# A change to a kernel

A Trainium2 kernel in raw Bass. Each change is traced through the code before it is run; then its result is given, and at the end why.

## The inputs

From the reference program:

~~~python
kernel_name = 'mk_gnn_preln_d4_gnn_r16_9e0f8b'
~~~

The reference program's inputs, by name, type and shape:

~~~text
x: float32 [6250, 96]
src: int32 [100000]
dst: int32 [100000]
L0_gnn_qW: float32 [96, 96]
L0_gnn_kW: float32 [96, 96]
L0_gnn_vW: float32 [96, 96]
L1_gnn_W: float32 [96, 96]
L1_gnn_b: float32 [96]
L3_gnn_W1: float32 [96, 96]
L3_gnn_b1: float32 [96]
L3_gnn_W2: float32 [96, 96]
L3_gnn_b2: float32 [96]
~~~

## The kernel

This version passes the check below. Parts that the changes do not touch are left out, as marked.

~~~python
from contextlib import ExitStack
import concourse.bass as bass
from concourse import mybir
ALU = mybir.AluOpType
ACT = mybir.ActivationFunctionType
AX = mybir.AxisListType
F32, F16, BF16, F8 = mybir.dt.float32, mybir.dt.float16, mybir.dt.bfloat16, mybir.dt.float8e4
I32, U16, U8 = mybir.dt.int32, mybir.dt.uint16, mybir.dt.uint8
P = 128
NODES, EDGES, D, HEADS = 6250, 100000, 96, 4
DH = D // HEADS
TILES = -(-NODES // P)
LAST = NODES - (TILES - 1) * P
GROUP = 2 * P
GROUPS = -(-NODES // GROUP)
WIDE = GROUPS * GROUP
PAIRS = (TILES + 1) // 2
BTILES = 2 * PAIRS
RUN = 36
TWOS_RUN = RUN // 2
EVEN = TILES // 4 * 4
CAP = P * RUN
SCAN = 125
COLS = EDGES // SCAN
STRIDE = 16
CHUNK = 5
CHUNKS = GROUPS // CHUNK
CP = 2 * CHUNKS
HIGH_D, LOW_D = 8, 16
FIRST_D = 64
EARLY = (CHUNKS - 1) * CHUNK
TURN = (6, BTILES // 2)
BANK = 4
UP = -(-GROUPS // BANK)
HOMES = 5
AV = D + HEADS + 1
RING = 7
BODIES = TILES // RING
# ... lines 39 to 48 left out
STEPS, ALPHA, BETA = 10, 0.1, 0.9
# ... lines 50 to 52 left out
        self.sem = k.top.enter_context(k.nc.semaphore(name))
        self.base = start
# ... lines 55 to 57 left out
    def at(self, n):
        return self.base + n
class Again(Sig):
    def __init__(self, k, old, n):
        self.sem, self.base = old.sem, n
        k.sigs.append(self)
class Beat(Sig):
    def __init__(self, k, name, per, primed=True):
        super().__init__(k, name, per if primed else 0)
        self.per = per
    def at(self, X, e):
        return X * self.per + (e + 1 + self.base)
class Kernel:
# ... lines 71 to 73 left out
    def sig(self, name, start=0):
        return Sig(self, name, start)
    def buf(self, ctx, name, shape, dt):
        return ctx.enter_context(self.nc.sbuf_tensor(name, shape, dt))
    def bank(self, ctx, name, dt=F32):
# ... lines 79 to 92 left out
    k.x_zero, k.dall_in, k.x_in, k.params_in = (k.sig(x) for x in ("x_zero", "dall_in", "x_in", "params_in"))
    k.below, k.first_ps, k.first, k.edges_in = (k.sig(x) for x in ("below", "first_ps", "first", "edges_in"))
    k.ln_x, k.ln_sum, k.ln_mean, k.ln_cen, k.ln_sq, k.ln_var, k.ln_vare, k.ln_std, k.ln_rstd, k.ln_h = (
        k.sig(x) for x in ("ln_x", "ln_sum", "ln_mean", "ln_cen", "ln_sq", "ln_var", "ln_vare", "ln_std", "ln_rstd",
                           "ln_h"))
    k.lin_tr, k.lin_copied, k.lin_mm, k.lin_out = (k.sig(x) for x in ("lin_tr", "lin_copied", "lin_mm", "lin_out"))
    k.x_plus, k.q_unit, k.q_unit_ps, k.q_root, k.q_scaled, k.q_per, k.q_hi, k.q_lo = (
        k.sig(x) for x in ("x_plus", "q_unit", "q_unit_ps", "q_root", "q_scaled", "q_per", "q_hi", "q_lo"))
# ... lines 101 to 104 left out
    k.bt, k.val, k.counted, k.before, k.same, k.prod, k.ranked, k.rank, k.hot_r, k.placed, k.slots_out = (
        k.sig(x) for x in ("bt", "val", "counted", "before", "same", "prod", "ranked", "rank", "hot_r", "placed",
                           "slots_out"))
# ... lines 108 to 110 left out
    k.most_s, k.most_ps, k.verdict = (k.sig(x) for x in ("most_s", "most_ps", "verdict"))
def constants_and_loads(k, x_in, dst_in, ws):
# ... lines 113 to 136 left out
    def scalar():
# ... lines 138 to 140 left out
        for i, w in enumerate((qw, kw, vw)):
            a.dma_start(k.wq[:, i * D:(i + 1) * D], w).then_inc(k.params_in.sem, 16)
        for b_, w, bias in zip(k.wl, (w1, w31, w32), (b1, b31, b32)):
            a.dma_start(b_[0:D, :], w).then_inc(k.params_in.sem, 16)
            a.dma_start(b_[D:D + 1, :], bias.rearrange("(a n) -> a n", a=1)).then_inc(k.params_in.sem, 16)
    gpsimd(), vector(), scalar(), sync()
def load_edges(k, src_in, dst_in):
    v, a, pe, pool, sp = k.v, k.a, k.pe, k.pool, k.sp
    with ExitStack() as ctx:
# ... lines 150 to 153 left out
        first = k.buf(ctx, "first", [1, GROUPS], I32)
# ... lines 155 to 158 left out
        def gpsimd():
            pool.iota(bound[:], [[GROUP, GROUPS]], base=0, channel_multiplier=0,
                      allow_small_or_imprecise_dtypes=True).then_inc(k.bound_in.sem, 1)
            for b in range(BODIES):
                pool.wait_ge(k.ln_h.sem, k.ln_h.at(b + 1))
# ... lines 164 to 189 left out
        def load(eng, g, buf_, arr):
            at = eng.value_load(first[0:1, g:g + 1], min_val=0, max_val=EDGES - CAP)
            eng.dma_start(buf_[:, g, :], arr[bass.ds(at, CAP)].rearrange("(p r) -> p r", p=P)).then_inc(k.edges_in.sem, 16)
# ... lines 193 to 209 left out
        for e in (v, a, pe, pool, sp):
            e.wait_ge(k.edges_in.sem, k.edges_in.at(32 * GROUPS))
            e.wait_ge(k.ln_h.sem, k.ln_h.at(0))
class Norm:
# ... lines 214 to 242 left out
    def shrink(self, b):
        k, v, t = self.k, self.k.v, tiles_of(b)
        v.wait_ge(k.ln_rstd.sem, k.ln_rstd.at(b + 1))
        v.scalar_tensor_tensor(k.H[:, t, :], k.H[:, t, :], 0.0, over(self.rstd[:, t], D),
                               ALU.max, ALU.mult).then_inc(k.ln_h.sem, 1)
    def scale(self, b):
# ... lines 249 to 252 left out
        v.scalar_tensor_tensor(k.H[:, t, :], k.H[:, t, :], 0.0, over(self.rstd[:, t], D),
                               ALU.max, ALU.mult).then_inc(k.ln_h.sem, 1)
# ... lines 255 to 278 left out
        self.k, self.src, self.w, self.cols, self.finish = k, src, w, cols, finish
# ... lines 280 to 342 left out
class Folded:
    PARTS = ((0, 4), (4, RING))
    def __init__(self, k, bank, src, w, ready, finish, second=None):
        self.k, self.bank, self.src, self.w, self.ready, self.finish = k, bank, src, w, ready, finish
# ... lines 347 to 400 left out
class Projection:
# ... lines 402 to 425 left out
    def units(self):
# ... lines 427 to 446 left out
        pool.memset(k.kv[:, TILES:BTILES, :, :], 0.0).then_inc(k.kv_zero.sem, 1)
# ... lines 448 to 477 left out
    def high(self, g):
        k, a = self.k, self.k.a
        a.wait_ge(k.lin_mm.sem, k.lin_mm.at(g + 1))
        for of, hi, _ in self.places(g):
# ... lines 482 to 486 left out
        for of, hi, lo in self.places(g):
# ... lines 488 to 497 left out
def load_slot_rows(k, tile, e):
    g0 = (e % CHUNKS) * CHUNK
    part, g0 = (0, g0) if g0 < EARLY else (1, g0 - EARLY)
    src = k.rows_d[part][tile, g0:g0 + CHUNK, :, :].rearrange("g i e -> (g i e)")
    k.sp.dma_start(k.rows[:, e % HOMES, :, :, :].rearrange("p g i e -> p (g i e)"),
                   src.partition_broadcast(P)).then_inc(k.rows_in[e % HOMES].sem, 16)
def bucket_edges(k, projection):
    v, a, pe, pool, sp = k.v, k.a, k.pe, k.pool, k.sp
    with ExitStack() as ctx:
        of_rows = k.rows[:].rearrange("p h c i e -> p (h c i e)")
        ti, valid, rel = (of_rows[:, 2 * i * GROUPS * RUN:2 * (i + 1) * GROUPS * RUN].bitcast(dt).rearrange(
            "p (g r) -> p g r", r=RUN) for i, dt in enumerate((I32, F32, F32)))
        base = k.buf(ctx, "base", [P, GROUPS], F32)
        tiles01 = k.buf(ctx, "tiles01", [P, 2, GROUPS, 2 * RUN], BF16)
        tile0, tile_odd = tiles01[:, 0, :, :], tiles01[:, 1, :, :]
        code = k.buf(ctx, "code", [P, GROUPS, RUN], U16)
        number_2 = k.buf(ctx, "number_2", [P, TILES, 2], BF16)
        count0_2 = k.buf(ctx, "count0_2", [P, P, 2], BF16)
        bt = [k.buf(ctx, f"bt{i}", [P, TWOS_RUN, TILES, 2], BF16) for i in range(2)]
        vals = [k.buf(ctx, f"vals{i}", [P, TWOS_RUN, TILES, 2], BF16) for i in range(2)]
        prod = k.buf(ctx, "prodb", [P, TWOS_RUN, TILES, 2], BF16)
        prod2 = k.buf(ctx, "prod2", [P, TWOS_RUN, EVEN // 2, 2], BF16)
        half = TWOS_RUN // 2
        near = [k.buf(ctx, f"near{i}", [P, 2, half, RUN], BF16) for i in range(2)]
        far = [k.buf(ctx, f"far{i}", [P, 2, half, TWOS_RUN], BF16) for i in range(2)]
        before = [k.buf(ctx, f"before{i}", [P, TILES, 2], BF16) for i in range(2)]
        rank = k.buf(ctx, "rankb", [P, RUN], BF16)
        onerank = k.buf(ctx, "onerank", [P, TWOS_RUN, P, 2], BF16)
        placed = k.buf(ctx, "placed", [P, BTILES, GROUPS], BF16)
        parts = ((0, EARLY), (EARLY, GROUPS))
        rows16 = [k.buf(ctx, f"rows16_{h}", [P, 2, BTILES, g1 - g0], F16) for h, (g0, g1) in enumerate(parts)]
# ... lines 529 to 535 left out
        half_d, lower = (spare[:, (2 + i) * GROUPS * RUN:(3 + i) * GROUPS * RUN].bitcast(I32).rearrange(
            "p (g r) -> p g r", r=RUN) for i in range(2))
        pc = k.bank(ctx, "pc2")
        pt = [pc[:].bitcast(F16), projection.turned[:].bitcast(F16)]
        n_early = 2 * -(-BTILES // TURN[0])
        pr = k.bank(ctx, "rank_ps")
        pp = [k.bank(ctx, f"pp{i}") for i in range(2)]
        po = k.bank(ctx, "po")
        third = RUN // 3
        tile1 = tile0[:, :, RUN:]
        def in_twos(row, n):
            return row.rearrange("p (a t) -> p a t", t=2).unsqueeze(2).to_broadcast([P, TWOS_RUN, n, 2])
        def of_group(t, g):
            return in_twos(t[:, g, :], TILES)
        def moved(g, row, first, n):
            of = tiles01[:, :, g, 0:RUN]
            return bass.AP(of.tensor, of.offset + 2 * row + first, [of.ap[0], of.ap[1], [2, half], [1, n]])
        def vector():
            projection.squares()
            v.tensor_scalar(count0_2[:], over(k.count1[:], 2), 1.0, None, ALU.subtract)
            v.tensor_copy(number_2[:], over(k.count1[:, 0:TILES], 2))
            v.tensor_copy(identh[:], k.ident[:])
            v.memset(placed[:, TILES:BTILES, :], 0.0)
            v.wait_ge(k.base1.sem, k.base1.at(2))
            v.tensor_tensor(rel, k.ed[:], over(base[:], RUN), ALU.subtract).then_inc(k.prepared.sem, 1)
# ... lines 561 to 564 left out
            v.tensor_scalar(valid, rel, float(GROUP - 1), None, ALU.is_le).then_inc(k.prepared.sem, 1)
# ... lines 566 to 572 left out
            v.scalar_tensor_tensor(tile1, ti, 1.0, valid, ALU.add, ALU.mult).then_inc(k.prepared.sem, 1)
            v.scalar_tensor_tensor(lower, lower, float(FIRST_D * P), k.es[:], ALU.add, ALU.add).then_inc(k.prepared.sem, 1)
            v.wait_ge(k.prepared.sem, k.prepared.at(7))
            v.tensor_copy(tile_odd[:, :, 0:2 * RUN - 1], tile0[:, :, 1:2 * RUN]).then_inc(k.prepared.sem, 1)
# ... lines 577 to 595 left out
        def decode(h):
            of = slice(*parts[h])
            v.wait_ge(k.slots_out.sem, k.slots_out.at(parts[h][1]))
# ... lines 599 to 611 left out
        def planes(h):
            of = slice(*parts[h])
            bits = placed[:, :, of].bitcast(U16)
# ... lines 615 to 621 left out
        def vector_count(g):
# ... lines 623 to 625 left out
                v.wait_ge(k.val.sem, k.val.at(g - 1))
                v.wait_ge(k.prod.sem, k.prod.at(2 * (g - 1)))
            v.tensor_tensor(bt[i][:], number_2[:].unsqueeze(1).to_broadcast([P, TWOS_RUN, TILES, 2]), of_group(tile1, g),
                            ALU.is_equal).then_inc(k.bt.sem, 1)
            if g >= 2:
                v.wait_ge(k.ranked.sem, k.ranked.at(g - 1))
            for to, row, first, n in ((near[i], half, 0, RUN), (far[i], 0, TWOS_RUN, TWOS_RUN)):
                v.tensor_tensor(to[:], tile1[:, g, first:].unsqueeze(1).unsqueeze(1).to_broadcast([P, 2, half, n]),
                                moved(g, row, first, n), ALU.is_equal).then_inc(k.same.sem, 1)
            v.wait_ge(k.bt.sem, k.bt.at(g + 1))
            if g >= 2:
                v.wait_ge(k.placed.sem, k.placed.at(g - 1))
            v.tensor_tensor(vals[i][:], bt[i][:], of_group(code[:].bitcast(BF16), g), ALU.mult).then_inc(k.val.sem, 1)
        def vector_before(g):
            v.wait_ge(k.before.sem, k.before.at(g + 1))
# ... lines 641 to 643 left out
            v.tensor_tensor(prod[:], bt[g % 2][:], before[g % 2][:].unsqueeze(1).to_broadcast([P, TWOS_RUN, TILES, 2]),
# ... lines 645 to 647 left out
        def vector_place(g):
            v.wait_ge(k.rank.sem, k.rank.at(g + 1))
            if g:
                v.wait_ge(k.placed.sem, k.placed.at(g))
            ranks = in_twos(rank[:], P)
            for r0 in range(0, TWOS_RUN, third // 2):
                v.tensor_tensor(onerank[:, r0:r0 + third // 2, :, :],
                                count0_2[:].unsqueeze(1).to_broadcast([P, third // 2, P, 2]),
                                ranks[:, r0:r0 + third // 2, :, :], ALU.is_equal).then_inc(k.hot_r.sem, 1)
        def gpsimd():
            pool.iota(base[:], [[GROUP, GROUPS]], base=0, channel_multiplier=0,
                      allow_small_or_imprecise_dtypes=True).then_inc(k.base1.sem, 1)
            pool.memset(tile0, 0.0).then_inc(k.base1.sem, 1)
        def tensor():
            for turn in range(GROUPS + 1):
# ... lines 663 to 679 left out
        def turn_rows(h, n, at):
            t0 = n // 2 * TURN[h]
            rows = flat(rows16[h][:, n % 2, t0:min(t0 + TURN[h], BTILES), :])
            pe.transpose(pt[h][0:rows.shape[1], at * P:(at + 1) * P], rows, identh[:]).then_inc(k.rows_t.sem, 1)
# ... lines 684 to 695 left out
        def tensor_count(g):
# ... lines 697 to 699 left out
            for r in range(RUN):
                t = pe.matmul(pp[g % 2][:, 0:TILES], k.tri[:], bt[g % 2][:, r // 2, :, r % 2], start=r == 0, stop=r == RUN - 1)
            t.then_inc(k.counted.sem, 1)
        def tensor_rank(g):
            i = g % 2
            to = pr[:, 0:RUN].rearrange("p (a t) -> p a t", t=2)
            parts = [(near[i][:, odd, j, :], pr[:, 0:RUN]) for odd in range(2) for j in range(half)]
            parts += [(far[i][:, odd, j, :], pr[:, TWOS_RUN:RUN]) for odd in range(2) for j in range(half)]
            parts += [(prod[:, :, j, :], to) for j in range(EVEN, TILES)] + [(prod2[:, :, j, :], to) for j in range(EVEN // 2)]
            pe.wait_ge(k.same.sem, k.same.at(2 * g + 2))
            pe.wait_ge(k.prod.sem, k.prod.at(2 * g + 2))
            if g:
                pe.wait_ge(k.rank.sem, k.rank.at(g))
            for n, (part, place_of) in enumerate(parts):
                t = pe.matmul(place_of, k.identb[:], part, start=n == 0, stop=n == len(parts) - 1)
            t.then_inc(k.ranked.sem, 1)
        def tensor_place(g):
            pe.wait_ge(k.val.sem, k.val.at(g + 1))
            if g:
                pe.wait_ge(k.slots_out.sem, k.slots_out.at(g))
            for r in range(RUN):
                if r % third == 0:
                    pe.wait_ge(k.hot_r.sem, k.hot_r.at(3 * g + r // third + 1))
                t = pe.matmul(po[:, 0:TILES], onerank[:, r // 2, :, r % 2], vals[g % 2][:, r // 2, :, r % 2],
                              start=r == 0, stop=r == RUN - 1)
            t.then_inc(k.placed.sem, 1)
        def scalar():
            for turn in range(GROUPS + 1):
                g = turn - 1
                if turn:
                    a.wait_ge(k.ranked.sem, k.ranked.at(g + 1))
                    if g:
                        a.wait_ge(k.hot_r.sem, k.hot_r.at(3 * g))
                    a.activation(rank[:], pr[:, 0:RUN], ACT.Copy).then_inc(k.rank.sem, 1)
# ... lines 734 to 741 left out
                if turn:
                    a.wait_ge(k.placed.sem, k.placed.at(g + 1))
                    a.activation(placed[:, 0:TILES, g:g + 1], po[:, 0:TILES].unsqueeze(2), ACT.Copy).then_inc(k.slots_out.sem, 1)
# ... lines 745 to 751 left out
        def spread(h, n0, n1):
            to = k.rows_d[h].rearrange("(x t) g i e -> i (t g) x e", t=TURN[h])
            m = min(TURN[h], BTILES - n0 // 2 * TURN[h]) * (parts[h][1] - parts[h][0])
            of = k.slot_rows[0:m, h * n_early + n0:h * n_early + n1, :].rearrange("p (x i) e -> p i x e", i=2)
            for i in range(2):
                sp.dma_start(to[i][0:m, n0 // 2:n1 // 2, :], of[:, i, :, :]).then_inc(k.rows_out[h].sem, 16)
# ... lines 758 to 773 left out
def attention_signals(k):
# ... lines 775 to 778 left out
        Beat(k, f"at_{x}", CP) for x in ("queried", "scored", "summed_qk", "clipped", "exped"))
    k.taken, k.kv_out = Beat(k, "at_taken", 3 * CP), Beat(k, "at_kv_out", 3 * CP)
    k.slots_s, k.high_d, k.parts_d = (Beat(k, f"at_{x}", n) for x, n in (("slots_s", 2), ("high_d", 2), ("parts_d", 4)))
    k.weighted, k.summed = Beat(k, "at_weighted", CP), Beat(k, "at_summed", CP)
    k.q_in, k.denom, k.inverse, k.normed = (Beat(k, f"at_{x}", 2) for x in ("q_in", "denom", "inverse", "normed"))
    k.ratio, k.totalled, k.degreed = (Beat(k, f"at_{x}", 2) for x in ("ratio", "totalled", "degreed"))
    k.added, k.added2 = k.sig("added"), k.sig("added2")
    k.row_out, k.col_out = ([Beat(k, f"at_{x}{b}", n) for b in range(2)] for x, n in (("row_out", 16 * CHUNKS + 16), ("col_out", 16)))
    k.out_c = Beat(k, "at_out_c", 2 * UP)
    k.av_set = k.sig("av_set")
def attention_and_adjacency(k, ctx):
    v, a, pe, pool, sp = k.v, k.a, k.pe, k.pool, k.sp
    rows = [k.rows[:, i, :, :, :] for i in range(HOMES)]
# ... lines 792 to 800 left out
    kv = [k.buf(ctx, f"kvs{i}", [P, CHUNK, 2 * D], F32) for i in range(2)]
# ... lines 802 to 806 left out
    row = [k.buf(ctx, f"row_{i}", [P, GROUPS, P], U16) for i in range(2)]
    col = [k.buf(ctx, f"col_{i}", [P, GROUPS, P], U16) for i in range(2)]
    rowsum = k.rowsum
    pr = k.bank(ctx, "pr")
# ... lines 811 to 829 left out
    def turn_counts(X, e):
# ... lines 831 to 837 left out
        sp.dma_start_transpose(col[b][:, g0:g1, :], flat(row[b][:, g0:g1, :])).then_inc(k.row_out[b].sem, 16)
    def store(X, b):
        sp.dma_start(k.c_d[2 * X + b, :, :], flat(row[b][:]).bitcast(U8)).then_inc(k.row_out[b].sem, 16)
# ... lines 841 to 844 left out
    def sync_step(X, c, first=False, chunks=CP):
# ... lines 846 to 859 left out
    def score(X, e):
# ... lines 861 to 865 left out
        v.tensor_tensor(qk[i][:].rearrange("p (g d) -> p g d", d=D), pq[i][:, 0:CHUNK * D].rearrange("p (g d) -> p g d", d=D),
                        kv[i][:, :, 0:D], ALU.mult).then_inc(k.scored.sem, 1)
# ... lines 868 to 885 left out
    def factors(X, e):
# ... lines 887 to 892 left out
        sixteen, half, place = (ss[b][:, i, :, :].unsqueeze(2) for i in range(1, 4))
        high = [P, GROUPS, HIGH_D, 2]
        low = [P, GROUPS, LOW_D // 2, 2]
        v.tensor_tensor(high_d[b][:], highs[:].unsqueeze(1).to_broadcast(high), sixteen.to_broadcast(high),
                        ALU.is_equal).then_inc(k.high_d.sem, 1)
        v.tensor_tensor(low_d[b][:], lows[:].unsqueeze(1).to_broadcast(low), place.to_broadcast(low),
                        ALU.is_equal).then_inc(k.parts_d.sem, 1)
        v.wait_ge(k.high_d.sem, k.high_d.at(X, b))
        v.tensor_tensor(high_d[b][:], high_d[b][:], half.to_broadcast(high), ALU.mult).then_inc(k.parts_d.sem, 1)
    def one_hots(X, e):
# ... lines 903 to 907 left out
        v.tensor_tensor(hs[i][:], k.count1[:].rearrange("p (a t) -> p a t", t=2).unsqueeze(1).to_broadcast(row_of),
                        ss[b][:, 0, g, :].unsqueeze(2).to_broadcast(row_of), ALU.is_equal).then_inc(k.hot.sem, 1)
        v.wait_ge(k.parts_d.sem, k.parts_d.at(X, 2 * b + 1))
        both = [P, CHUNK, HIGH_D, LOW_D // 2, 2]
        v.tensor_tensor(hd[i][:], high_d[b][:, g, :, :].unsqueeze(3).to_broadcast(both),
                        low_d[b][:, g, :, :].unsqueeze(2).to_broadcast(both), ALU.mult).then_inc(k.hot_d.sem, 1)
# ... lines 914 to 916 left out
    def vector_step(X, c, first=False, chunks=CP):
# ... lines 918 to 941 left out
    def denominate(X, b):
# ... lines 943 to 947 left out
        pool.tensor_copy(k.odeg[:, bass.ds(2 * X + b, 1)], sums[b][:, AV - 1:AV]).then_inc(k.degreed.sem, 1)
# ... lines 949 to 957 left out
    def gpsimd_step(X, c, first=False, chunks=CP):
# ... lines 959 to 1004 left out
    def build(X, e):
# ... lines 1006 to 1008 left out
        for g in range(CHUNK):
# ... lines 1010 to 1012 left out
            of, to = hs[i][:, g].rearrange("p a t -> p (a t)"), hd[i][:, g].rearrange("p a b t -> p (a b t)")
            pe.matmul(pc[u % 2][:, part * P:(part + 1) * P], of, to, start=True,
                      stop=True).then_inc(k.built.sem, 1)
    def tensor_step(X, c, first=False, chunks=CP):
# ... lines 1017 to 1023 left out
    def evacuate(X, e):
# ... lines 1025 to 1027 left out
        for u, g, count in units(e):
            a.wait_ge(k.built.sem, k.built.at(X, GROUPS * b + g + count - 1))
            k.settle(a)
            a.activation(flat(row[b][:, g:g + count, :]), pc[u % 2][:, 0:count * P], ACT.Copy,
                         accum_out=rowsum[:, bass.ds(X * (2 * UP) + u, 1)]).then_inc(k.out_c.sem, 1)
# ... lines 1033 to 1055 left out
    def copy_sums(X, e):
# ... lines 1057 to 1059 left out
        a.activation(sums[b][:], pr[:, 0:AV], ACT.Copy).then_inc(k.totalled.sem, 1)
    def scalar_step(X, c, first=False, chunks=CP):
# ... lines 1062 to 1086 left out
    def vector():
        for i in range(2):
            v.memset(wv[i][:, :, AV - 1:AV], 1.0).then_inc(k.av_set.sem, 1)
# ... lines 1090 to 1106 left out
    def scalar():
        paired(a, scalar_step, meanwhile=lambda: norm.square(0))
        a.wait_ge(k.ln_h.sem, k.ln_h.at(1))
# ... lines 1110 to 1116 left out
def add_rows(k, b):
    v, t, last = k.v, tiles_of(b), RING * b + RING - 1
    v.wait_ge(k.normed.sem, k.normed.at(last // 2, last % 2))
    v.tensor_tensor(k.X[:, t, :], k.X[:, t, :], k.R[:, t, :], ALU.add).then_inc(k.added.sem, 1)
    v.wait_ge(k.added.sem, k.added.at(b + 1))
# ... lines 1122 to 1124 left out
class Verdict:
    def __init__(self, k, bank):
        self.k, self.bank = k, bank
    def fullest(self):
# ... lines 1129 to 1132 left out
        v.tensor_scalar(k.filled[:], k.filled[:], float(EDGES), None, ALU.is_equal).then_inc(k.most_s.sem, 1)
# ... lines 1134 to 1146 left out
        pe.matmul(self.bank[0:1, 0:P], k.most[:], k.ident[:], start=True, stop=True).then_inc(k.most_ps.sem, 1)
    def judge(self):
        k, v, high = self.k, self.k.v, self.k.highest
        v.wait_ge(k.most_ps.sem, k.most_ps.at(1))
        v.tensor_reduce(high[:], self.bank[0:1, 0:P], AX.X, ALU.max).then_inc(k.verdict.sem, 1)
        v.wait_ge(k.verdict.sem, k.verdict.at(1))
        v.tensor_scalar(high[:], high[:], 0.5, None, ALU.is_le).then_inc(k.verdict.sem, 1)
        v.wait_ge(k.verdict.sem, k.verdict.at(2))
        v.tensor_tensor(k.fits[:], k.filled[:], high[:], ALU.mult).then_inc(k.verdict.sem, 1)
    def load(self):
        k = self.k
        for e in (k.v, k.a, k.pe, k.pool, k.sp):
            e.wait_ge(k.verdict.sem, k.verdict.at(3))
        return k.nc.values_load(k.fits[0:1, 0:1], min_val=0, max_val=1)
def dense_signals(k):
    k.ring_in = [k.sig(f"ring{r}") for r in range(RING)]
    k.used, k.free, k.done = k.sig("used", RING - 1), k.sig("free", RING), k.sig("done", RING)
    k.w2_set, k.unit_root, k.shrunk = (k.sig(x) for x in ("w2_set", "unit_root", "shrunk"))
    k.u_set, k.exps, k.prods, k.hi, k.res, k.lo, k.hi2, k.res2, k.lo2 = (
        k.sig(x) for x in ("u_set", "exps", "prods", "hi", "res", "lo", "hi2", "res2", "lo2"))
    k.low, k.sums, k.den_ok, k.inv, k.msg = (k.sig(x) for x in ("low", "sums", "den_ok", "inv", "msg"))
    k.agg = k.sig("agg", 1)
    k.deg0, k.deg_sqrt, k.deg_rec, k.deg_end = (k.sig(x) for x in ("deg0", "deg_sqrt", "deg_rec", "deg_end"))
    k.begun, k.part = k.sig("begun"), k.sig("part")
    k.z_sum, k.uf, k.u_hi, k.u_res, k.u_ready = (k.sig(x) for x in ("z_sum", "uf", "u_hi", "u_res", "u_ready"))
    k.ended, k.scaled = k.sig("ended"), k.sig("scaled")
    k.unit, k.unit_ps, k.per_unit = (k.sig(x) for x in ("unit", "unit_ps", "per_unit"))
    k.x_out = k.sig("x_out")
def edge_signals(k):
    k.e_all, k.e_in, k.e_ix, k.e_row = (k.sig(x) for x in ("e_all", "e_in", "e_ix", "e_row"))
    k.e_rel, k.e_hot = k.sig("e_rel", 1), k.sig("e_hot", 1)
    k.e_sum, k.e_acc = k.sig("e_sum", 1), k.sig("e_acc", 1)
    k.e_qk, k.e_score, k.e_clip, k.e_exp, k.e_pub, k.e_rows, k.e_zero = (
        Again(k, s, n) for s, n in ((k.bound_in, 1), (k.q_root, 1), (k.first_ps, 1), (k.q_unit_ps, 1), (k.dall_in, 16),
                                 (k.first, 2), (k.base1, 2)))
class Blocks:
    def __init__(self, k, ps, U, cols, verdict=None):
        self.k, self.ps, self.U, self.cols, self.verdict = k, ps, U, cols, verdict
    @staticmethod
    def load(k, i, r):
        p, odd = i % BODIES // 2, i % BODIES % 2
        g0 = RING * p + (BANK - 1) * odd
        src = k.c_d[r * RING:(r + 1) * RING, :, g0 * GROUP:(g0 + BANK) * GROUP]
        k.sp.dma_start(k.ring[r][:].rearrange("p (t e) -> p t e", t=RING),
                       src.rearrange("t p e -> p t e")).then_inc(k.ring_in[r].sem, 16)
    def loads(self, i, r0=0):
        k, sp = self.k, self.k.sp
        for r in range(r0, RING):
# ... lines 1195 to 1201 left out
    def products(self, i, u_last, folded):
        k, pe, odd = self.k, self.k.pe, i % BODIES % 2
        U, ready = self.U[i // BODIES], u_last[i // BODIES]
        for r in range(RING):
# ... lines 1206 to 1223 left out
            elif self.verdict and r == RING - 1:
                pe.wait_ge(k.verdict.sem, k.verdict.at(1))
# ... lines 1226 to 1242 left out
def softmax_dense(k, ps, bank, low, Y, Ua):
    v, a, pe = k.v, k.a, k.pe
    with ExitStack() as ctx:
        cols = 4 * D + 1
        U = low[:, 0:2 * TILES * cols].bitcast(F16).rearrange("p (t c) -> p t c", c=cols)
        verdict = Verdict(k, bank)
# ... lines 1249 to 1258 left out
        def vector():
# ... lines 1260 to 1280 left out
            for i in range(BODIES):
                v.wait_ge(k.agg.sem, k.agg.at(i))
                tiles = tiles_of(i)
                for h, (j0, j1) in enumerate(Folded.PARTS):
# ... lines 1285 to 1300 left out
                    v.scalar_tensor_tensor(num, num, 4.0, inverse, ALU.mult, ALU.mult).then_inc(k.msg.sem, 1)
                    v.wait_ge(k.msg.sem, k.msg.at(2 * n + 1))
                    v.tensor_tensor(num, num, eps, ALU.add).then_inc(k.msg.sem, 1)
                    v.wait_ge(k.msg.sem, k.msg.at(2 * n + 2))
# ... lines 1305 to 1332 left out
        def scalar():
            for b in range(BODIES):
                t = tiles_of(b)
                if b:
                    a.wait_ge(k.ln_h.sem, k.ln_h.at(b + 1))
# ... lines 1338 to 1445 left out
def begin(k, b):
    v, t = k.v, tiles_of(b)
    v.wait_ge(k.ln_h.sem, k.ln_h.at(b + 1))
# ... lines 1449 to 1486 left out
def appnp_and_convolutions(k, ctx, ps, bank, low, Ua, out):
    v, a, pe, sp = k.v, k.a, k.pe, k.sp
    half = TILES * D * 4
# ... lines 1490 to 1499 left out
    def loads(n):
        for r in range(RING):
            sp.wait_ge(k.done.sem, k.done.at(RING * n["at"] + r + 1 - RING))
# ... lines 1503 to 1506 left out
            pe.wait_ge(k.free.sem, k.free.at(RING * n["at"] + r + 1 - RING))
            pe.wait_ge(k.ring_in[r].sem, k.ring_in[r].at(16 * n["at"] + 16))
# ... lines 1509 to 1517 left out
    def rows(n):
# ... lines 1519 to 1544 left out
        def bodies(step, U, Un, first=0):
# ... lines 1546 to 1562 left out
    def last_rows():
        for n in last_numbers():
# ... lines 1565 to 1573 left out
            v.wait_ge(k.uf.sem, k.uf.at(RING * n["at"] + RING))
# ... lines 1575 to 1578 left out
            v.wait_ge(k.ln_h.sem, k.ln_h.at(b + 1))
# ... lines 1580 to 1626 left out
    def last_sums(i):
        for h, (j0, j1) in enumerate(Folded.PARTS):
# ... lines 1629 to 1633 left out
            v.tensor_tensor(z[:, of, :], z[:, of, :], under(unit.unit[:], j1 - j0), ALU.mult).then_inc(k.msg.sem, 1)
            v.wait_ge(k.msg.sem, k.msg.at(BODIES + h))
# ... lines 1636 to 1640 left out
    def vector():
        for i in range(both):
# ... lines 1643 to 1651 left out
            if second:
                v.tensor_tensor(z[:], z[:], under(unit.unit[:], RING), ALU.mult).then_inc(k.msg.sem, 1)
                v.wait_ge(k.msg.sem, k.msg.at(b + 1))
# ... lines 1655 to 1685 left out
    def store(i):
# ... lines 1687 to 1689 left out
        parts = Folded.PARTS if b == BODIES - 1 else ((0, RING),)
# ... lines 1691 to 1722 left out
class Edges:
    def __init__(self, k, ctx, src_in, dst_in):
        self.k = k
        self.src = k.buf(ctx, "e_src", [SCAN, COLS], I32)
        self.dst = k.buf(ctx, "e_dst", [SCAN, COLS], I32)
        self.ix = k.buf(ctx, "e_ixb", [SCAN, 2], I32)
# ... lines 1729 to 1731 left out
        self.row = k.buf(ctx, "e_rowb", [SCAN, 3 * D], F32)
        self.kv = k.buf(ctx, "e_kv", [SCAN, 3 * D], F32)
        self.msg = k.buf(ctx, "e_msg", [SCAN, 2 * D + 1], F32)
# ... lines 1735 to 1738 left out
        self.m_d = k.nc.dram_tensor("e_pairs", [TILES * P, 2 * D + 1], F32).ap()
        self.u_d = k.nc.dram_tensor("e_rows_d", [TILES * P, D], F32).ap()
        k.sp.dma_start(self.src[:], src_in.rearrange("(p e) -> p e", p=SCAN)).then_inc(k.e_in.sem, 16)
        k.sp.dma_start(self.dst[:], dst_in.rearrange("(p e) -> p e", p=SCAN)).then_inc(k.e_in.sem, 16)
        k.v.tensor_scalar(self.count0[:], k.count1[0:SCAN, 0:P], 1.0, None, ALU.subtract).then_inc(k.e_zero.sem, 1)
        for e in (k.v, k.pool):
            e.wait_ge(k.e_in.sem, k.e_in.at(32))
            e.wait_ge(k.e_zero.sem, k.e_zero.at(1))
        k.e_in.base += 32
        k.e_zero.base += 1
    def publish(self, table, rows):
        k = self.k
        k.e_rows.base += 1
        k.e_pub.base += 16
        k.sp.wait_ge(k.e_rows.sem, k.e_rows.at(0))
        k.sp.dma_start(table.rearrange("(k p) f -> p k f", p=P), rows).then_inc(k.e_pub.sem, 16)
        for e in (k.v, k.a, k.pool):
            e.wait_ge(k.e_pub.sem, k.e_pub.at(0))
    def sum(self, loads, key, width, attend=False):
        k = self.k
        v, a, pe, pool = k.v, k.a, k.pe, k.pool
        n = len(loads)
        def gpsimd():
            pool.wait_ge(k.e_zero.sem, k.e_zero.at(1))
            with pool.Fori(0, COLS) as e:
                pool.wait_ge(k.e_acc.sem, k.e_acc.at(TILES * e))
                k.settle(pool)
                for m, (table, index, into) in enumerate(loads):
                    pool.tensor_copy(self.ix[:, m:m + 1], index[:, bass.ds(e, 1)]).then_inc(k.e_ix.sem, 1)
                    pool.wait_ge(k.e_ix.sem, k.e_ix.at(n * e + m + 1))
                    k.settle(pool)
                    pool.indirect_dma_start(into, None, table, bass.IndirectOffsetOnAxis(
                        ap=self.ix[:, m:m + 1], axis=0)).then_inc(k.e_row.sem, 16)
        def attention(e):
            q, key_rows, val = self.row[:, 0:D], self.kv[:, D:2 * D], self.kv[:, 2 * D:3 * D]
            v.tensor_tensor(self.msg[:, 0:D], q, key_rows, ALU.mult).then_inc(k.e_qk.sem, 1)
            v.wait_ge(k.e_qk.sem, k.e_qk.at(e + 1))
            v.tensor_reduce(self.sc[:], self.msg[:, 0:D].rearrange("p (h d) -> p h d", d=DH), AX.X,
                            ALU.add).then_inc(k.e_score.sem, 1)
            v.wait_ge(k.e_score.sem, k.e_score.at(e + 1))
            v.tensor_scalar(self.sc[:], self.sc[:], 10.0, -10.0, ALU.min, ALU.max).then_inc(k.e_clip.sem, 1)
            v.memset(self.msg[:, D + HEADS:AV], 1.0)
            v.wait_ge(k.e_exp.sem, k.e_exp.at(e + 1))
            v.tensor_tensor(self.msg[:, 0:D].rearrange("p (h d) -> p h d", d=DH),
                            val.rearrange("p (h d) -> p h d", d=DH), over(self.msg[:, D:D + HEADS], DH), ALU.mult)
        def vector():
            v.memset(self.acc[:, :, 0:width], 0.0).then_inc(k.e_zero.sem, 1)
            v.wait_ge(k.e_zero.sem, k.e_zero.at(1))
            with v.Fori(0, COLS) as e:
                v.wait_ge(k.e_hot.sem, k.e_hot.at(TILES * e))
                v.wait_ge(k.e_rel.sem, k.e_rel.at((TILES + 1) * e))
                k.settle(v)
                v.tensor_copy(self.rel[:], key[:, bass.ds(e, 1)]).then_inc(k.e_rel.sem, 1)
                v.wait_ge(k.e_row.sem, k.e_row.at(16 * n * e + 16 * n))
                k.settle(v)
                if attend:
                    attention(e)
                with v.Fori(0, TILES) as b:
                    v.wait_ge(k.e_rel.sem, k.e_rel.at((TILES + 1) * e + b + 1))
                    v.wait_ge(k.e_sum.sem, k.e_sum.at(TILES * e + b))
                    k.settle(v)
                    v.tensor_scalar(self.hot[:], self.count0[:], self.rel[:], None, ALU.is_equal).then_inc(k.e_hot.sem, 1)
                    v.wait_ge(k.e_hot.sem, k.e_hot.at(TILES * e + b + 1))
                    v.tensor_scalar(self.rel[:], self.rel[:], float(P), None, ALU.subtract).then_inc(k.e_rel.sem, 1)
                    v.wait_ge(k.e_acc.sem, k.e_acc.at(TILES * e + b))
                    v.wait_ge(k.e_sum.sem, k.e_sum.at(TILES * e + b + 1))
                    k.settle(v)
                    part = flat(self.acc[:, bass.ds(b, 1), 0:width])
                    v.tensor_tensor(part, part, self.ps[:, 0:width], ALU.add).then_inc(k.e_acc.sem, 1)
        def scalar():
            with a.Fori(0, COLS) as e:
                a.wait_ge(k.e_clip.sem, k.e_clip.at(e + 1))
                a.activation(self.msg[:, D:D + HEADS], self.sc[:], ACT.Exp).then_inc(k.e_exp.sem, 1)
        def tensor():
            with pe.Fori(0, COLS) as e:
                pe.wait_ge(k.e_row.sem, k.e_row.at(16 * n * e + 16 * n))
                k.settle(pe)
                with pe.Fori(0, TILES) as b:
                    pe.wait_ge(k.e_hot.sem, k.e_hot.at(TILES * e + b + 1))
                    pe.wait_ge(k.e_acc.sem, k.e_acc.at(TILES * e + b))
                    pe.matmul(self.ps[:, 0:width], self.hot[:], self.msg[:, 0:width], start=True,
                              stop=True).then_inc(k.e_sum.sem, 1)
        gpsimd(), vector(), tensor()
        if attend:
            scalar()
            for s in (k.e_qk, k.e_score, k.e_clip, k.e_exp):
                s.base += COLS
        k.e_zero.base += 1
        for s, per in ((k.e_ix, n), (k.e_row, 16 * n), (k.e_rel, TILES + 1), (k.e_hot, TILES), (k.e_sum, TILES),
                       (k.e_acc, TILES)):
            s.base += per * COLS
        for e in (v, a, pe, pool, k.sp):
            e.wait_ge(k.e_acc.sem, k.e_acc.at(0))
def general_layers(k, x_in, src_in, dst_in, out):
# ... lines 1833 to 1835 left out
    q_d = k.nc.dram_tensor("e_qkv", [TILES * P, 3 * D], F32).ap()
# ... lines 1837 to 1844 left out
    v.wait_ge(k.ln_h.sem, k.ln_h.at(0))
# ... lines 1846 to 1848 left out
    with ExitStack() as ctx:
# ... lines 1850 to 1852 left out
        sp.dma_start(q_d.rearrange("(k p) f -> p k f", p=P), qkv[:]).then_inc(k.e_all.sem, 16)
        for e in (v, a, sp, k.pool):
            e.wait_ge(k.e_all.sem, k.e_all.at(16))
    with ExitStack() as ctx:
        E = Edges(k, ctx, src_in, dst_in)
        wide = E.wide
        def step(ins, n=1):
            ins.then_inc(k.e_rows.sem, n)
            k.e_rows.base += n
            v.wait_ge(k.e_rows.sem, k.e_rows.at(0))
        E.sum([(q_d, E.src, E.row[:]), (q_d, E.dst, E.kv[:])], E.src, AV, attend=True)
        den = wide[:, :, 0:HEADS]
        step(v.tensor_scalar(den, E.acc[:, :, D:D + HEADS], EPS_ATT, None, ALU.add))
        step(v.reciprocal(den, den))
        for h in range(HEADS):
            step(v.tensor_tensor(k.T[:, :, h * DH:(h + 1) * DH], E.acc[:, :, h * DH:(h + 1) * DH],
                                 den[:, :, h:h + 1].to_broadcast([P, TILES, DH]), ALU.mult))
        v.tensor_copy(k.odeg[:, 0:TILES], E.acc[:, :, AV - 1])
        step(v.tensor_tensor(k.X[:], k.X[:], k.T, ALU.add))
        layernorm(k)
        a.wait_ge(k.ln_h.sem, k.ln_h.at(0))
        a.activation(wide[:, :, 0:D], k.H[:], ACT.Exp).then_inc(k.exps.sem, 1)
        k.exps.base += 1
        v.wait_ge(k.exps.sem, k.exps.at(0))
        v.tensor_tensor(wide[:, :, D:2 * D], k.H[:], wide[:, :, 0:D], ALU.mult)
        v.memset(wide[:, :, 2 * D:2 * D + 1], 1.0).then_inc(k.e_rows.sem, 1)
        E.publish(E.m_d, wide[:])
        E.sum([(E.m_d, E.src, E.msg[:])], E.dst, 2 * D + 1)
        e, m = wide[:, :, 0:D], wide[:, :, D:2 * D]
        den, num = E.acc[:, :, 0:D], E.acc[:, :, D:2 * D]
        v.tensor_scalar(e, den, 0.5, EPS_MSG, ALU.is_gt, ALU.mult)
        step(v.tensor_scalar(m, den, 0.5, None, ALU.max))
        step(v.reciprocal(m, m))
# ... lines 1886 to 1888 left out
        step(v.tensor_copy(k.ideg[:], E.acc[:, :, 2 * D]))
        for x in (k.pe, a):
            x.wait_ge(k.e_rows.sem, k.e_rows.at(0))
        linear(k, "e_l1", k.T, k.wl[0], D, True, v, add_to_x(k))
        degree_columns(k, 1.0)
        layernorm(k)
        for b in range(BODIES):
            begin(k, b)
        k.begun.base += BODIES
        k.part.base += BODIES
        v.wait_ge(k.part.sem, k.part.at(0))
        v.sem_inc(k.e_rows.sem, 1)
        for s in range(STEPS):
            E.publish(E.u_d, k.T)
            E.sum([(E.u_d, E.dst, E.msg[:, 0:D])], E.src, D)
            step(v.tensor_tensor(k.T, E.acc[:, :, 0:D], over(k.g[:], D), ALU.mult))
            v.tensor_tensor(k.T, k.T, k.H[:], ALU.add).then_inc(k.e_rows.sem, 1)
        k.e_rows.base += 1
        v.wait_ge(k.e_rows.sem, k.e_rows.at(0))
        for b in range(BODIES):
            end_appnp(k, b)
        k.ended.base += BODIES
        k.ln_x.base += BODIES
        layernorm(k)
        v.wait_ge(k.ln_h.sem, k.ln_h.at(0))
        for name, w, eng, finish in (("e_l3a", k.wl[1], a, relu_to_h), ("e_l3b", k.wl[2], v, relu_add_to_x)):
            v.tensor_tensor(k.T, k.H[:], over(k.dinv[:], D), ALU.mult).then_inc(k.e_rows.sem, 1)
            E.publish(E.u_d, k.T)
            E.sum([(E.u_d, E.src, E.msg[:, 0:D])], E.dst, D)
            step(v.tensor_tensor(k.T, k.T, E.acc[:, :, 0:D], ALU.add))
            step(v.tensor_tensor(k.T, k.T, over(k.dinv[:], D), ALU.mult))
            for x in (k.pe, a):
                x.wait_ge(k.e_rows.sem, k.e_rows.at(0))
            linear(k, name, k.T, w, D, True, eng, finish(k))
    store_x(k, out)
def gnn(nc, x_in, src_in, dst_in, qw, kw, vw, w1, b1, w31, b31, w32, b32, out):
    with ExitStack() as top:
# ... lines 1926 to 1930 left out
        k.rows_d = [nc.dram_tensor(f"slot_rows_d{h}", [-(-BTILES // TURN[h]) * TURN[h], n, 2, P], F16).ap()
                    for h, n in enumerate((EARLY, CHUNK))]
        k.c_d = nc.dram_tensor("adjacency", [BTILES, P, WIDE], U8).ap()
# ... lines 1934 to 1959 left out
        with ExitStack() as ctx:
# ... lines 1961 to 1967 left out
            with ExitStack() as c2:
# ... lines 1969 to 1973 left out
                for e in (v, a, pe, pool, sp):
                    e.wait_ge(k.params_in.sem, k.params_in.at(16 * 9))
# ... lines 1976 to 2002 left out
~~~

## The check

Each version is built for the chip and then run in the instruction-level simulator with its race detector on. The run must end, and the outputs must be finite and agree with the reference within bounds. A version can fail by a data race, a semaphore race, a deadlock, NaN or inf, wrong values, a read of memory that it has not written, or a refusal by the build. The simulator fills memory that was never written with NaN and refuses most reads of bytes that still belong to an earlier tile.

## Change 1, to the kernel above

~~~diff
--- before.py
+++ after.py
@@ -16,8 +16,10 @@
 WIDE = GROUPS * GROUP
 PAIRS = (TILES + 1) // 2
 BTILES = 2 * PAIRS
-RUN = 36
+RUN = 34
 TWOS_RUN = RUN // 2
+NEAR = TWOS_RUN // 2
+FAR = TWOS_RUN - NEAR
 EVEN = TILES // 4 * 4
 CAP = P * RUN
 SCAN = 125
@@ -517,9 +519,8 @@
         vals = [k.buf(ctx, f"vals{i}", [P, TWOS_RUN, TILES, 2], BF16) for i in range(2)]
         prod = k.buf(ctx, "prodb", [P, TWOS_RUN, TILES, 2], BF16)
         prod2 = k.buf(ctx, "prod2", [P, TWOS_RUN, EVEN // 2, 2], BF16)
-        half = TWOS_RUN // 2
-        near = [k.buf(ctx, f"near{i}", [P, 2, half, RUN], BF16) for i in range(2)]
-        far = [k.buf(ctx, f"far{i}", [P, 2, half, TWOS_RUN], BF16) for i in range(2)]
+        near = [k.buf(ctx, f"near{i}", [P, 2, NEAR, RUN], BF16) for i in range(2)]
+        far = [k.buf(ctx, f"far{i}", [P, 2, FAR, 2 * FAR], BF16) for i in range(2)]
         before = [k.buf(ctx, f"before{i}", [P, TILES, 2], BF16) for i in range(2)]
         rank = k.buf(ctx, "rankb", [P, RUN], BF16)
         onerank = k.buf(ctx, "onerank", [P, TWOS_RUN, P, 2], BF16)
@@ -541,15 +542,15 @@
         pr = k.bank(ctx, "rank_ps")
         pp = [k.bank(ctx, f"pp{i}") for i in range(2)]
         po = k.bank(ctx, "po")
-        third = RUN // 3
+        third = 2 * -(-TWOS_RUN // 3)
         tile1 = tile0[:, :, RUN:]
         def in_twos(row, n):
             return row.rearrange("p (a t) -> p a t", t=2).unsqueeze(2).to_broadcast([P, TWOS_RUN, n, 2])
         def of_group(t, g):
             return in_twos(t[:, g, :], TILES)
-        def moved(g, row, first, n):
+        def moved(g, row, rows, first, n):
             of = tiles01[:, :, g, 0:RUN]
-            return bass.AP(of.tensor, of.offset + 2 * row + first, [of.ap[0], of.ap[1], [2, half], [1, n]])
+            return bass.AP(of.tensor, of.offset + 2 * row + first, [of.ap[0], of.ap[1], [2, rows], [1, n]])
         def vector():
             projection.squares()
             v.tensor_scalar(count0_2[:], over(k.count1[:], 2), 1.0, None, ALU.subtract)
@@ -629,9 +630,9 @@
                             ALU.is_equal).then_inc(k.bt.sem, 1)
             if g >= 2:
                 v.wait_ge(k.ranked.sem, k.ranked.at(g - 1))
-            for to, row, first, n in ((near[i], half, 0, RUN), (far[i], 0, TWOS_RUN, TWOS_RUN)):
-                v.tensor_tensor(to[:], tile1[:, g, first:].unsqueeze(1).unsqueeze(1).to_broadcast([P, 2, half, n]),
-                                moved(g, row, first, n), ALU.is_equal).then_inc(k.same.sem, 1)
+            for to, row, rows, first, n in ((near[i], FAR, NEAR, 0, RUN), (far[i], 0, FAR, 2 * NEAR, 2 * FAR)):
+                v.tensor_tensor(to[:], tile1[:, g, first:].unsqueeze(1).unsqueeze(1).to_broadcast([P, 2, rows, n]),
+                                moved(g, row, rows, first, n), ALU.is_equal).then_inc(k.same.sem, 1)
             v.wait_ge(k.bt.sem, k.bt.at(g + 1))
             if g >= 2:
                 v.wait_ge(k.placed.sem, k.placed.at(g - 1))
@@ -651,9 +652,9 @@
                 v.wait_ge(k.placed.sem, k.placed.at(g))
             ranks = in_twos(rank[:], P)
             for r0 in range(0, TWOS_RUN, third // 2):
-                v.tensor_tensor(onerank[:, r0:r0 + third // 2, :, :],
-                                count0_2[:].unsqueeze(1).to_broadcast([P, third // 2, P, 2]),
-                                ranks[:, r0:r0 + third // 2, :, :], ALU.is_equal).then_inc(k.hot_r.sem, 1)
+                r1 = min(r0 + third // 2, TWOS_RUN)
+                v.tensor_tensor(onerank[:, r0:r1, :, :], count0_2[:].unsqueeze(1).to_broadcast([P, r1 - r0, P, 2]),
+                                ranks[:, r0:r1, :, :], ALU.is_equal).then_inc(k.hot_r.sem, 1)
         def gpsimd():
             pool.iota(base[:], [[GROUP, GROUPS]], base=0, channel_multiplier=0,
                       allow_small_or_imprecise_dtypes=True).then_inc(k.base1.sem, 1)
@@ -703,8 +704,8 @@
         def tensor_rank(g):
             i = g % 2
             to = pr[:, 0:RUN].rearrange("p (a t) -> p a t", t=2)
-            parts = [(near[i][:, odd, j, :], pr[:, 0:RUN]) for odd in range(2) for j in range(half)]
-            parts += [(far[i][:, odd, j, :], pr[:, TWOS_RUN:RUN]) for odd in range(2) for j in range(half)]
+            parts = [(near[i][:, odd, j, :], pr[:, 0:RUN]) for odd in range(2) for j in range(NEAR)]
+            parts += [(far[i][:, odd, j, :], pr[:, 2 * NEAR:RUN]) for odd in range(2) for j in range(FAR)]
             parts += [(prod[:, :, j, :], to) for j in range(EVEN, TILES)] + [(prod2[:, :, j, :], to) for j in range(EVEN // 2)]
             pe.wait_ge(k.same.sem, k.same.at(2 * g + 2))
             pe.wait_ge(k.prod.sem, k.prod.at(2 * g + 2))
@@ -782,7 +783,7 @@
     k.weighted, k.summed = Beat(k, "at_weighted", CP), Beat(k, "at_summed", CP)
     k.q_in, k.denom, k.inverse, k.normed = (Beat(k, f"at_{x}", 2) for x in ("q_in", "denom", "inverse", "normed"))
     k.ratio, k.totalled, k.degreed = (Beat(k, f"at_{x}", 2) for x in ("ratio", "totalled", "degreed"))
-    k.added, k.added2 = k.sig("added"), k.sig("added2")
+    k.added = k.sig("added")
     k.row_out, k.col_out = ([Beat(k, f"at_{x}{b}", n) for b in range(2)] for x, n in (("row_out", 16 * CHUNKS + 16), ("col_out", 16)))
     k.out_c = Beat(k, "at_out_c", 2 * UP)
     k.av_set = k.sig("av_set")
@@ -1173,9 +1174,10 @@
     k.unit, k.unit_ps, k.per_unit = (k.sig(x) for x in ("unit", "unit_ps", "per_unit"))
     k.x_out = k.sig("x_out")
 def edge_signals(k):
-    k.e_all, k.e_in, k.e_ix, k.e_row = (k.sig(x) for x in ("e_all", "e_in", "e_ix", "e_row"))
-    k.e_rel, k.e_hot = k.sig("e_rel", 1), k.sig("e_hot", 1)
-    k.e_sum, k.e_acc = k.sig("e_sum", 1), k.sig("e_acc", 1)
+    k.e_rowed = [k.sig(f"e_row{i}") for i in range(4)]
+    k.e_rel, k.e_hot, k.e_acc = (k.sig(x, 1) for x in ("e_rel", "e_hot", "e_acc"))
+    k.e_all, k.e_in, k.e_ix, k.e_sum = (
+        Again(k, s, n) for s, n in ((k.params_in, 16 * 9), (k.placed, GROUPS), (k.hot_r, 3 * GROUPS), (k.slots_out, GROUPS)))
     k.e_qk, k.e_score, k.e_clip, k.e_exp, k.e_pub, k.e_rows, k.e_zero = (
         Again(k, s, n) for s, n in ((k.bound_in, 1), (k.q_root, 1), (k.first_ps, 1), (k.q_unit_ps, 1), (k.dall_in, 16),
                                  (k.first, 2), (k.base1, 2)))
@@ -1754,8 +1756,9 @@
         k.sp.dma_start(table.rearrange("(k p) f -> p k f", p=P), rows).then_inc(k.e_pub.sem, 16)
         for e in (k.v, k.a, k.pool):
             e.wait_ge(k.e_pub.sem, k.e_pub.at(0))
-    def sum(self, loads, key, width, attend=False):
+    def sum(self, loads, key, width, rowed, attend=False):
         k = self.k
+        e_row = k.e_rowed[rowed]
         v, a, pe, pool = k.v, k.a, k.pe, k.pool
         n = len(loads)
         def gpsimd():
@@ -1768,7 +1771,7 @@
                     pool.wait_ge(k.e_ix.sem, k.e_ix.at(n * e + m + 1))
                     k.settle(pool)
                     pool.indirect_dma_start(into, None, table, bass.IndirectOffsetOnAxis(
-                        ap=self.ix[:, m:m + 1], axis=0)).then_inc(k.e_row.sem, 16)
+                        ap=self.ix[:, m:m + 1], axis=0)).then_inc(e_row.sem, 16)
         def attention(e):
             q, key_rows, val = self.row[:, 0:D], self.kv[:, D:2 * D], self.kv[:, 2 * D:3 * D]
             v.tensor_tensor(self.msg[:, 0:D], q, key_rows, ALU.mult).then_inc(k.e_qk.sem, 1)
@@ -1789,7 +1792,7 @@
                 v.wait_ge(k.e_rel.sem, k.e_rel.at((TILES + 1) * e))
                 k.settle(v)
                 v.tensor_copy(self.rel[:], key[:, bass.ds(e, 1)]).then_inc(k.e_rel.sem, 1)
-                v.wait_ge(k.e_row.sem, k.e_row.at(16 * n * e + 16 * n))
+                v.wait_ge(e_row.sem, e_row.at(16 * n * e + 16 * n))
                 k.settle(v)
                 if attend:
                     attention(e)
@@ -1811,7 +1814,7 @@
                 a.activation(self.msg[:, D:D + HEADS], self.sc[:], ACT.Exp).then_inc(k.e_exp.sem, 1)
         def tensor():
             with pe.Fori(0, COLS) as e:
-                pe.wait_ge(k.e_row.sem, k.e_row.at(16 * n * e + 16 * n))
+                pe.wait_ge(e_row.sem, e_row.at(16 * n * e + 16 * n))
                 k.settle(pe)
                 with pe.Fori(0, TILES) as b:
                     pe.wait_ge(k.e_hot.sem, k.e_hot.at(TILES * e + b + 1))
@@ -1824,7 +1827,7 @@
             for s in (k.e_qk, k.e_score, k.e_clip, k.e_exp):
                 s.base += COLS
         k.e_zero.base += 1
-        for s, per in ((k.e_ix, n), (k.e_row, 16 * n), (k.e_rel, TILES + 1), (k.e_hot, TILES), (k.e_sum, TILES),
+        for s, per in ((k.e_ix, n), (e_row, 16 * n), (k.e_rel, TILES + 1), (k.e_hot, TILES), (k.e_sum, TILES),
                        (k.e_acc, TILES)):
             s.base += per * COLS
         for e in (v, a, pe, pool, k.sp):
@@ -1860,7 +1863,7 @@
             ins.then_inc(k.e_rows.sem, n)
             k.e_rows.base += n
             v.wait_ge(k.e_rows.sem, k.e_rows.at(0))
-        E.sum([(q_d, E.src, E.row[:]), (q_d, E.dst, E.kv[:])], E.src, AV, attend=True)
+        E.sum([(q_d, E.src, E.row[:]), (q_d, E.dst, E.kv[:])], E.src, AV, 0, attend=True)
         den = wide[:, :, 0:HEADS]
         step(v.tensor_scalar(den, E.acc[:, :, D:D + HEADS], EPS_ATT, None, ALU.add))
         step(v.reciprocal(den, den))
@@ -1877,7 +1880,7 @@
         v.tensor_tensor(wide[:, :, D:2 * D], k.H[:], wide[:, :, 0:D], ALU.mult)
         v.memset(wide[:, :, 2 * D:2 * D + 1], 1.0).then_inc(k.e_rows.sem, 1)
         E.publish(E.m_d, wide[:])
-        E.sum([(E.m_d, E.src, E.msg[:])], E.dst, 2 * D + 1)
+        E.sum([(E.m_d, E.src, E.msg[:])], E.dst, 2 * D + 1, 0)
         e, m = wide[:, :, 0:D], wide[:, :, D:2 * D]
         den, num = E.acc[:, :, 0:D], E.acc[:, :, D:2 * D]
         v.tensor_scalar(e, den, 0.5, EPS_MSG, ALU.is_gt, ALU.mult)
@@ -1892,15 +1895,17 @@
         linear(k, "e_l1", k.T, k.wl[0], D, True, v, add_to_x(k))
         degree_columns(k, 1.0)
         layernorm(k)
+        k.ln_h.base -= BODIES
         for b in range(BODIES):
             begin(k, b)
+        k.ln_h.base += BODIES
         k.begun.base += BODIES
         k.part.base += BODIES
         v.wait_ge(k.part.sem, k.part.at(0))
         v.sem_inc(k.e_rows.sem, 1)
         for s in range(STEPS):
             E.publish(E.u_d, k.T)
-            E.sum([(E.u_d, E.dst, E.msg[:, 0:D])], E.src, D)
+            E.sum([(E.u_d, E.dst, E.msg[:, 0:D])], E.src, D, 1 + 2 * s // STEPS)
             step(v.tensor_tensor(k.T, E.acc[:, :, 0:D], over(k.g[:], D), ALU.mult))
             v.tensor_tensor(k.T, k.T, k.H[:], ALU.add).then_inc(k.e_rows.sem, 1)
         k.e_rows.base += 1
@@ -1914,7 +1919,7 @@
         for name, w, eng, finish in (("e_l3a", k.wl[1], a, relu_to_h), ("e_l3b", k.wl[2], v, relu_add_to_x)):
             v.tensor_tensor(k.T, k.H[:], over(k.dinv[:], D), ALU.mult).then_inc(k.e_rows.sem, 1)
             E.publish(E.u_d, k.T)
-            E.sum([(E.u_d, E.src, E.msg[:, 0:D])], E.dst, D)
+            E.sum([(E.u_d, E.src, E.msg[:, 0:D])], E.dst, D, 3)
             step(v.tensor_tensor(k.T, k.T, E.acc[:, :, 0:D], ALU.add))
             step(v.tensor_tensor(k.T, k.T, over(k.dinv[:], D), ALU.mult))
             for x in (k.pe, a):
~~~

### Trace

**Step 1. The hunks in order.**
1. `RUN = 34`, new `NEAR`, `FAR`. Touches `CAP`, `TWOS_RUN` and every buffer sized by them.
2. `near`/`far` reshaped.
3. `third` rounds up, and `moved` takes `rows`.
4. `vector_count` builds `near`/`far` from new rows and starts.
5. `vector_place` has a short last piece, touching `onerank` and `hot_r`.
6. `tensor_rank` uses new column ranges of PSUM bank `pr`.
7. `k.added2` is removed.
8. `edge_signals`: four `e_rowed` signals. `e_all`, `e_in`, `e_ix`, `e_sum` reuse `params_in`, `placed`, `hot_r`, `slots_out`.
9. `Edges.sum` takes `rowed`, and its callers pass 0, 0, `1 + 2 * s // STEPS`, 3.
10. `ln_h.base` is lowered around `begin`.

**Step 2. Sizes.** TWOS_RUN = 17, NEAR = 8, FAR = 9, CAP = 128·34 = 4352. `k.rows` holds 5·5·2·128 = 6400 F16 values per partition. The three views end at 2·3·25·34 = 5100, inside it. Each slice of 1700 F16 becomes 850 words, which is 25·34, and starts at 3400·i bytes, a multiple of 4. `in_twos` splits 34 into 17·2 without remainder. The source of `spare` and the shapes of `k.es`/`k.ed` are left out. The visible request on `spare` falls from 3600 to 3400 elements.

**Step 3. Do the shifts still cover every earlier edge?** `tile1[r]` lies at `tile0[34 + r]`, and `tile_odd[x]` is `tile0[x + 1]`. `moved` reads index 2(row + j) + odd + first + c with r = first + c, so the shift is 34 − 2(row + j) − odd.
- Near: row 9, j 0..7. 2(row + j) + odd runs 18..33, so the shifts are 16 down to 1, for all r 0..33.
- Far: row 0, j 0..8. The value runs 0..17, so the shifts are 34 down to 17, for r 16..33.

Each shift 1..34 occurs once. A shift of 17 or more can meet a real predecessor only for r ≥ 17, and far begins at 16. At r = 16 it reads index 33 or lower, in the half set by `pool.memset(tile0, 0.0)`. A valid edge has `tile1` ≥ 1 from `(ti + 1) * valid`, so it never equals that zero, and invalid edges contribute nothing through their rank. The split is exact.

**Step 4. Bounds and initialisation of those reads.** The largest near index is 2·16 + 33 = 65, and `tile_odd` is written over 0..66. The largest far index is 16 + 16 + 17 = 49. In `tile1[:, g, 16:]` 18 elements remain, equal to `2 * FAR`. The outputs are [P,2,8,34] and [P,2,9,18], matching the buffers. There are four dimensions, as before, and both operands are SBUF bf16 on the Vector engine.

**Step 5. PSUM accumulation in `tensor_rank`.** The first matmul is a near part with `start=True` on `pr[:, 0:34]`, covering every column later used. Far parts are 18 wide and go to `pr[:, 16:34]`. Column c of far is r = 16 + c, the same offset as `first`. `prod[:, :, j, :]` is 17·2 into `to` of 17·2. No second start occurs within the group, so the hazard that the Trainium skill's PSUM page describes, a second `first_mm` clearing bits, is absent. `ranked` still rises once per group and `same` twice, so `same.at(2 * g + 2)` holds.

**Step 6. Does the uneven third break `hot_r`?** `third` = 2·6 = 12. `range(0, 17, 6)` gives 0, 6, 12 with r1 = 6, 12, 17: three increments. In `tensor_place`, r = 0, 12, 24 wait for 3g+1, 3g+2, 3g+3. At r = 0..11 rows 0..5 are read, at 12..23 rows 6..11, at 24..33 rows 12..16. Each lies in the piece already awaited. Group 0 waits 1, 2, 3, group 12 waits 37, 38, 39, and group 24 waits 73, 74, 75. The Scalar engine's `hot_r.at(3 * g)` and the total of 75 stay right.

**Step 7. Capacity.** A group of 256 nodes has on average 100000·256/6250 = 4096 edges. The window is 4352, leaving 256 spare, where 4608 left 512. If destinations are random and sorted, the spread is about 63, so the spare is about four spreads per group over 24 full groups. How `first` is rounded is left out, with `STRIDE = 16` suggesting a few tens of edges at most. An overflow would make `filled` differ from EDGES and send the run to `general_layers` rather than lose edges. For the last group, `max_val` is 100000 − 4352 = 95648, below its start near 98304, so the window reaches the end and earlier edges must be rejected by the mask, as with 36. This is a small residual risk, not a demonstrated fault.

**Step 8. `added2`.** The printed `add_rows` uses only `k.added`, and no printed line names `added2`. Three lines right after that function are left out, so a use there cannot be excluded.

**Step 9. Reused semaphores.** `params_in` receives 3 + 2·3 = 9 DMA increments of 16, so base 144 is right. `placed` gets one per group, 25. `hot_r` gets 75. `slots_out` gets 25. `e_sum.at(0)` is 25 and already met, replacing the primed 1. Could an old wait be met by a new increment? The last `hot_r` wait on TensorE precedes `placed` 25, which precedes `slots_out` 25, which the Vector engine awaits in `decode(1)`. All five engines then wait for `verdict.at(3)` in `Verdict.load` before branching. The new increments come after that.

`e_in` places DMA increments on a semaphore standing at 25, and its users wait for 57. The Trainium skill's DMA page advises a dedicated semaphore, zero at first DMA use. Arithmetically only both full increments reach 57, so no partial arrival meets it. Whether the builder objects is not shown. This is the oddest point of the diff.

**Step 10. `e_rowed`.** `1 + 2 * s // STEPS` gives 1 for s 0..4 and 2 for s 5..9. Totals: index 0, 25600 + 12800 = 38400. Indices 1 and 2, 64000 each. Index 3, 25600. Waiter, increment and base all use the local `e_row`. Semaphores: 8 plus `added2` before, 7 after, so none too many.

**Step 11. `ln_h.base`.** Elsewhere `layernorm(k)` is followed by `ln_h.at(0)`, so the base is already advanced. `begin` waits for `at(b + 1)`, which on the advanced base would ask beyond the signals given. Lowering by 7 makes the waits fall on the seven just produced, and raising by 7 restores the base. This changes only the general path and asks for less.

**Step 12. Weighing.** No fault is established. The riskiest new access is the far comparison starting at column 16, closed by `pr[:, 2 * NEAR:RUN]` together with the shift count of Step 3. Remaining doubts are the tighter window, the DMA use of `placed`, and unseen lines that assume 36. The forecast is a pass.

Verdict before the run: it passes the check (chance of passing: 85 in 100).

### Result

The version passed the check.

## Why change 1 passed

A near version deadlocked:

~~~text
DeadlockException: Deadlock detected!
simulate(): machine quiescent with 17 timeline(s) still parked — deadlock:
  core 0 I-26225: parked on SemWait { wait: SyncWait { sync_type: semaphore, id: 121, ant_name: Some("ln_h"), wait_mode: sem_ge_imm, wait_value: Some(50), wait_reg: None }, receive_overhead_ns: 7 }
  core 0 I-26255: parked on SemWait { wait: SyncWait { sync_type: semaphore, id: 110, ant_name: Some("first"), wait_mode: sem_ge_imm, wait_value: Some(16), wait_reg: None }, receive_overhead_ns: 0 }
[cut]
~~~

From that version to this one (the hunks that bear on the fault; 18 others are left out):

~~~diff
--- before.py
+++ after.py
@@ -1151,5 +1152,5 @@
         v.tensor_reduce(high[:], self.bank[0:1, 0:P], AX.X, ALU.max).then_inc(k.verdict.sem, 1)
         v.wait_ge(k.verdict.sem, k.verdict.at(1))
-        v.tensor_scalar(high[:], high[:], -1.0, None, ALU.is_le).then_inc(k.verdict.sem, 1)
+        v.tensor_scalar(high[:], high[:], 0.5, None, ALU.is_le).then_inc(k.verdict.sem, 1)
         v.wait_ge(k.verdict.sem, k.verdict.at(2))
         v.tensor_tensor(k.fits[:], k.filled[:], high[:], ALU.mult).then_inc(k.verdict.sem, 1)
@@ -1893,6 +1896,8 @@
         degree_columns(k, 1.0)
         layernorm(k)
+        k.ln_h.base -= BODIES
         for b in range(BODIES):
             begin(k, b)
+        k.ln_h.base += BODIES
         k.begun.base += BODIES
         k.part.base += BODIES
~~~

The place that could most easily have broken is `begin` in `general_layers`. It waits for `k.ln_h.at(b + 1)`. Printed callers follow `layernorm(k)` with `k.ln_h.at(0)`, so the base already stands past that norm's increments. `k.ln_h.base -= BODIES` puts the seven waits back onto them, and `k.ln_h.base += BODIES` restores the base.

The near version lacks that pair. Its message shows a wait for `ln_h` 50, that is 49 + 1, with 49 = 7·7. With the pair, the waits would be 43 to 49. The parked wait for `first` 16 is likely Sync in `publish`: `e_rows` reuses `first`, and its next increment, `v.sem_inc(k.e_rows.sem, 1)`, stands behind `begin` on the Vector engine.

The near version also compares with `-1.0`, which likely makes `fits` 0 and forces this path. The kernel before the change has the same uncorrected base but compares with `0.5`; likely its verdict chose the dense path, which protected it.

On the default path, shifts 1 to 16 and 17 to 34 each occur once, and `hot_r` still gets three increments per group.

The rule comes from the code, and the message confirms it: a wait beyond every increment that can precede it never ends.

On a chip. No chip run of this version is shown, and a pass in the simulator leaves that open.

The trace in hindsight. The forecast was right. Step 11 names the near version's fault: on the advanced base `begin` "would ask beyond the signals given", which is what the near version shows at 50. For the dense path that the passing run probably took, Steps 2 to 6 carry the forecast. The recount agrees: 38400, 64000, 64000 and 25600 in Step 10, 57 in Step 9, index 65 in Step 4.

Step 7 rested on a guess about how `first` is rounded, Step 8 on three left-out lines, and Step 9 on an unprinted call of `decode(1)`. The pass settles the build's acceptance and the doubt about lines assuming 36. It likely does not exercise DMA increments on `placed`, since the dense path was probably taken; whether the near version had the same reuse is not printed, so that reuse counts as not shown to run in the general path.

To carry over. When a helper waits relative to a movable semaphore base, check at each caller whether that base has already been advanced past the increments meant. Do this also on a fallback path that the test's inputs may never take.
